# A change to a kernel

A Trainium2 kernel in raw Bass. Each change is traced through the code before it is run; then its result is given, and at the end why.

## The inputs

From the reference program:

~~~python
kernel_name = 'mk_decoder_preln_d1_seqx_r4_df1a2f'
~~~

The reference program's inputs, by name, type and shape:

~~~text
x: float32 [2, 512, 1024]
ctx_4096: float32 [2, 1024, 1024]
L0_attn_Wq: float32 [4096, 1024]
L0_attn_Wk_down: float32 [256, 1024]
L0_attn_Wv_down: float32 [256, 1024]
L0_attn_Wk_up: float32 [1024, 256]
L0_attn_Wv_up: float32 [1024, 256]
L0_attn_Wo: float32 [1024, 4096]
L0_xattn_x1_scale: float32 [1]
L0_xattn_x1_zp: float32 [1]
L0_xattn_x2_scale: float32 [1]
L0_xattn_x2_zp: float32 [1]
L0_ffn_A_w: float32 [512, 1024]
L0_ffn_B_w: float32 [1024, 512]
L0_ffn_Wq_w: float32 [16, 1024]
L0_ffn_keys: float32 [64, 16]
~~~

## The kernel

This version passes the check below. Parts that the changes do not touch are left out, as marked.

~~~python
from contextlib import ExitStack
import concourse.bass as bass
from concourse import mybir
ALU = mybir.AluOpType
ACT = mybir.ActivationFunctionType
F32 = mybir.dt.float32
F16 = mybir.dt.float16
BF16 = mybir.dt.bfloat16
P = 128
BATCH, SEQ, DIM = 2, 512, 1024
TOK = BATCH * SEQ
TT = TOK // P
KT = DIM // P
HEADS, KV_HEADS, HD = 32, 8, 128
GROUP = HEADS // KV_HEADS
LAT = HD // 4
QT = SEQ // P
HALF = 512
CTX_K, CTX_N = 1024, 1024
EXPERTS, RANK, TOP_K, ROUTER = 64, 8, 16, 16
BOTTLE = EXPERTS * RANK
BT = BOTTLE // P
EPS = 1e-5
S_H = 2.0 ** 8
S_W = 2.0 ** 8
# ... lines 26 to 29 left out
S_P = 2.0 ** 8
S_O = 2.0 ** 6
LAT_OUT = S_LAT / (S_H * S_W)
# ... lines 33 to 39 left out
S_AT = {3: 0, 2: 4 * P, 0: 7 * P, 1: 8 * P}
# ... lines 41 to 43 left out
O_AT = {q: (QT - 1 - q) * P for q in range(QT)}
PV_BANK = 5
WO_BANK = (6, 7)
DOWN_BANK = (4, 5, 6, 7)
# ... lines 48 to 51 left out
FFN_OUT = (32 / TOP_K) / (S_Z * S_W)
# ... lines 53 to 56 left out
CTX_CHUNKS = BATCH * CTX_K // P
TURN_BANK = 0
X_BANK = (1, 2)
H_BANK = (3, 4)
# ... lines 61 to 67 stand in the diff
WO_CHUNKS = 2 * TT
WO_STEP = 4
# ... lines 70 to 84 left out
CYCLES = 2 * KV_HEADS - 1
# ... lines 86 to 88 left out
KV_ORDER = tuple(range(1, KV_HEADS)) + (0,)
# ... lines 90 to 99 left out
def wo_span(first, u):
    if u >= UNITS - 2:
        return 0, 0, range(WO_STEP * (u - UNITS + 2), WO_STEP * (u - UNITS + 3))
    if first:
        return 0, 0, range(0)
    if u < 2:
        return 0, 1, range(WO_STEP * (u + 2), WO_STEP * (u + 3))
    return 1, 1, range(WO_STEP * (u - 2), WO_STEP * (u - 1))
# ... lines 108 to 114 stand in the diff
def kind_of(g):
    if not isinstance(g, int):
        return "mid"
    return {0: "first", KV_HEADS - 1: "last"}.get(g, "mid")
SIDE = 3
B_PIECES = 2 * BT
def decoder_layer(nc, x, ctx_in, wq, wdown, wup, wo, a_w, b_w, router_w, keys, quant, ctx_whole, b_whole, kv_whole, out):
# ... lines 122 to 124 left out
    def sem(name):
        return ctx.enter_context(nc.semaphore(name))
    with ctx:
        ps = ctx.enter_context(nc.psum_tensor("ps", [P, 8, HALF], F32))
        x_sb = sb("x_sb", [P, TT, DIM], F32)
# ... lines 130 to 132 left out
        wq_in = sb("wq_in", [P, 4, HALF], F32)
        wq_sb = sb("wq_sb", [P, 4, 2, HALF], F16)
        q_tmp = sb("q_tmp", [P, 4, SEQ], F32)
        wo_in = sb("wo_in", [P, 2, DIM], F32)
# ... lines 137 to 143 left out
        ident = sb("ident", [P, P], F32)
# ... lines 145 to 154 left out
        ident_b = sb("ident_b", [P, P], BF16)
# ... lines 156 to 164 left out
        both_scales = sb("both_scales", [P, 1], F32)
        shift = sb("shift", [P, 2], F32)
        shift_scaled = sb("shift_scaled", [P, 3], F32)
        ones = sb("ones", [P, P], F16)
        ctx_sum = sb("ctx_sum", [P, BATCH, CTX_N], F16)
# ... lines 170 to 181 left out
        a_sb = flat(h_b[:, 4:6, :, :, :]).rearrange("p (m n d) -> p m n d", m=2, n=KT // 2)
        b_parts = (flat(h_b[:, 6:7, :, :, :]).rearrange("p (g n) -> p g n", n=HALF),
                   o_t[:, 0:2, :, :].rearrange("p a b c -> p (a b c)").rearrange("p (g n) -> p g n", n=HALF))
# ... lines 185 to 192 stand in the diff
        r_q = mask[0:2 * ROUTER, 2 * P:4 * P].rearrange("p (a n) -> p a n", a=2)
        ctx_q = flat(h_b[:, 0:4, :, :, :]).bitcast(BF16).rearrange("p (b k n) -> p b k n", b=BATCH, k=KT)
        x_q = prob_t[:, :, 0, 0:KT, :].rearrange("p a k n -> p a (k n)").bitcast(BF16)
        x_qt = q_t[:, 0:2, :, :].rearrange("p a b c -> p a (b c)").bitcast(BF16)
        z_t = q_t[:, 2:4, :, :].rearrange("p a b c -> p a b c")
        h3 = (k_t[:, :, :].rearrange("p a b -> p (a b)").bitcast(F32),
# ... lines 199 to 205 stand in the diff
                return b12
            return h_b[:, H_BLOCK[{(0, 0): "B11", (0, 1): "B21", (1, 1): "B22"}[b, j]], :, :, :]
# ... lines 208 to 215 left out
        ctx_loaded = [sem(f"ctx_loaded{n}") for n in range(BATCH)]
# ... lines 217 to 221 left out
        kv_stored = [sem(f"kv_stored{n}") for n in range(2)]
        k_loaded = sem("k_loaded")
# ... lines 224 to 230 stand in the diff
        prob_normed = sem("prob_normed")
        var_done = sem("var_done")
# ... lines 233 to 236 left out
        wq_lo = sem("wq_lo")
        wo_lo = sem("wo_lo")
        up_lo = sem("up_lo")
# ... lines 240 to 248 left out
        up_hi = sem("up_hi")
# ... lines 250 to 260 left out
        ctx_summed = sem("ctx_summed")
# ... lines 262 to 264 left out
        x_qt_copied = sem("x_qt_copied")
# ... lines 266 to 273 left out
        x_rounded = sem("x_rounded")
        column_read = sem("column_read")
        x_added = sem("x_added")
# ... lines 277 to 280 left out
        z_gated = sem("z_gated")
        zt_lo = sem("zt_lo")
        out_done = sem("out_done")
        x_turned = sem("x_turned")
        column_done = sem("column_done")
        x_done = sem("x_done")
# ... lines 287 to 290 left out
        z_turned = sem("z_turned")
        out_full = sem("out_full")
# ... lines 293 to 299 left out
        wo_read = sem("wo_read")
# ... lines 301 to 305 left out
        combined = sem("combined")
# ... lines 307 to 309 left out
        def latent_views(b, hp, half, j):
            bank = ps[:, DOWN_BANK[hp], :]
            src = bank[64 * half:64 * half + 64, :].rearrange("p (t i j) -> p i j t", i=4, j=2)[:, :, j, :]
            at = b * SEQ + 64 * (2 * hp + half)
            return src, [lat[64 * j:64 * j + 64, part, :, at:at + 64] for part in range(2)]
# ... lines 315 to 318 left out
        def _(sp):
            sp.dma_start(x_sb[:, 0, :], x[0]).then_inc(x_loaded[0], 16)
            for n in range(DOWN):
                sp.dma_start(x_sb[:, n + 1, :], x[n + 1]).then_inc(x_loaded[n + 1], 16)
# ... lines 323 to 329 stand in the diff
            for n in range(2):
                sp.dma_start(keys_sb[n * ROUTER:(n + 1) * ROUTER, :], keys[:, :]).then_inc(router_loaded, 16)
            def load_wq(place, head):
                half = place % 2
                sp.dma_start(wq_in[:, place, :], wq[head][:, half * HALF:(half + 1) * HALF]).then_inc(wq_loaded[place], 16)
            for place in range(4):
                load_wq(place, place // 2)
            def load_wo(h):
                j = h[1] % 2
                sp.wait_ge(wo_lo, DOWN + 4 * h[0] + h[1] - 1)
                sp.dma_start(wo_in[:, j, :], wo[4 * h[0] + h[1]]).then_inc(wo_loaded[j], 16)
            def load_a(n):
                if n < 2:
                    sp.wait_ge(wq_lo, 7 * (CYCLES - 1) + 11)
                else:
                    sp.wait_ge(wq_lo, 7 * (CYCLES - 1) + 11 + n - 1)
                sp.dma_start(wq_in[:, 2 * (n % 2):2 * (n % 2) + 2, :].rearrange("p a b -> p (a b)"), a_w[:, n, :])\
                    .then_inc(a_loaded[n % 2], 16)
            def refill_wq(g, u):
                m = 2 * g + u // PAIR_UNITS
                head = 4 * g + 2 * (u // PAIR_UNITS) + 4
                if u % PAIR_UNITS == 1:
                    sp.wait_ge(wq_summed, 4 * m + 4)
                    sp.wait_ge(wq_lo, 7 * m + 8)
                    load_wq(A11, head)
                    load_wq(A21, head + 1)
                if u % PAIR_UNITS == 2:
                    sp.wait_ge(wq_lo, 7 * m + 10)
                    load_wq(A22, head + 1)
                if u % PAIR_UNITS == 3:
                    sp.wait_ge(wq_lo, 7 * m + 11)
# ... lines 361 to 378 left out
            def load_ctx(b):
                sp.wait_ge(prod_done, 7 * CYCLES)
                sp.wait_ge(ctx_stored, 16 * KT * (b + 1))
                sp.dma_start(ctx_q[:, b, :, :], ctx_whole[b * KT:(b + 1) * KT].rearrange("c p n -> p c n"))\
                    .then_inc(ctx_loaded[b], 16)
            def load_b_part(part):
                sp.wait_ge(b_stored, 16 * B_PIECES)
                if part == 0:
                    sp.wait_ge(prod_done, 7 * CYCLES)
                else:
                    sp.wait_ge(wo_done, LAST_WO + 2 * WO_STEP)
                sp.dma_start(b_parts[part], b_whole[:, :, part * HALF:(part + 1) * HALF].rearrange("g p n -> p g n"))\
                    .then_inc(b_loaded[part], 16)
            def load_k(g):
                sp.wait_ge(scores_done, 3 * UNITS * g)
                sp.sem_inc(sp_passed)
                sp.dma_start(k_t[:, :, :].rearrange("p a b -> p (a b)"), kv_whole[g][:, 0:2 * TOK]).then_inc(k_loaded, 16)
# ... lines 396 to 410 left out
            def group(g):
                first, last = kind_of(g) == "first", kind_of(g) == "last"
                for u in range(UNITS):
                    if not (first and u == 0):
# ... lines 415 to 420 stand in the diff
                    if u == 1 and not first:
                        load_v(g)
                    if not last:
# ... lines 424 to 434 left out
                    if u == 5:
                        store_b(g)
                        load_chunk(g, 1)
                        if last:
                            load_a(2)
                    if u == 6:
                        load_wo((g, 3))
                        if last:
# ... lines 443 to 455 stand in the diff
                        load_wq(place, 2 + place // 2)
                sp.wait_ge(gen_read, 2 * DOWN + 4 * (n + 1))
                sp.dma_start(kv_whole[KV_ORDER[n]], kv_stage[:, n % 2, :, :, :].rearrange("p a b c -> p (a b c)"))\
# ... lines 459 to 461 left out
            for n in range(2):
                sp.dma_start(wo_in[:, n, :], wo[n]).then_inc(wo_loaded[n], 16)
# ... lines 464 to 472 left out
            for t in range(TT):
                sp.wait_ge(out_done, 2 * t + 2)
                sp.dma_start(out[t], x_sb[:, t, :]).then_inc(stored, 16)
            sp.wait_ge(stored, 16 * TT)
        @block.gpsimd
        def _(pool):
            nc.gpsimd.memset(ident[:, :], 0.0).then_inc(consts, 1)
            nc.gpsimd.memset(mask[:, :], 0.0).then_inc(consts, 1)
            nc.gpsimd.memset(minus_half[:, :], -0.5).then_inc(consts, 1)
            nc.gpsimd.memset(ones[:, :], 1.0).then_inc(consts, 1)
            nc.gpsimd.memset(ctx_sum[:, :, :], 0.0).then_inc(ctx_summed, 1)
# ... lines 484 to 492 left out
            def part_sums(n):
# ... lines 494 to 502 left out
                for i, (place, left_, op, right) in enumerate(chain):
# ... lines 504 to 508 left out
                    at = q_tmp[:, place, :]
                    nc.gpsimd.tensor_tensor(at, at if left_ is None else left_, right, op).then_inc(t_op, 1)
# ... lines 511 to 595 left out
        def _(act):
            def split_hi(dst, src, signal, scale):
                nc.scalar.activation(dst, src, ACT.Copy, scale=scale).then_inc(signal, 1)
# ... lines 599 to 655 left out
            def latent_hi(b, hp):
                act.wait_ge(gen_done, b * DOWN + hp + 1)
                for half in range(2):
                    for j in range(2):
                        src, (hi, _) = latent_views(b, hp, half, j)
                        ins = nc.scalar.activation(hi, src, ACT.Copy, scale=LAT_OUT)
                ins.then_inc(gen_hi, 1)
# ... lines 663 to 674 left out
            for t in range(TT):
# ... lines 676 to 680 left out
                    ln1_apply(t + 2)
# ... lines 682 to 691 stand in the diff
            up_split(0)
# ... lines 693 to 695 left out
            split_hi(router_sb[:, :, 0, :], router_in[:, :].rearrange("p (k r) -> p k r", r=ROUTER), router_hi, S_W)
# ... lines 697 to 734 left out
            def a_split(n):
                act.wait_ge(a_loaded[n % 2], 16 * (n // 2 + 1))
                act.wait_ge(prod_done, 7 * CYCLES)
# ... lines 738 to 776 left out
            def exponentials(g, n):
                act.wait_ge(scores_read, UNITS * g + n + 1)
                for q in range(QT):
                    at = prob[:, n % 2, S_AT[q]:S_AT[q] + (q + 1) * P]
                    ins = nc.scalar.activation(at, at, ACT.Exp, bias=neg_max[:, n % 2, q:q + 1],
                                               scale=SOFTMAX, accum_out=row_sum[:, n % 2, q:q + 1])
                ins.then_inc(exp_done, 1)
            def group(g):
                first, last = kind_of(g) == "first", kind_of(g) == "last"
# ... lines 786 to 830 left out
            def scale_rows(t):
                act.wait_ge(ln2_done, t + 1)
                if t >= 2:
                    act.wait_ge(x_rounded, t - 1)
                nc.scalar.activation(hn[:, t % 2, :], x_sb[:, t, :], ACT.Identity, bias=x_bias[:, t:t + 1],
                                     scale=x_scale[:, 1, t:t + 1]).then_inc(x_affine, 1)
            def sum_rows(t):
                act.wait_ge(x_rounded, t + 1)
                nc.scalar.activation(side_out[:, t % 2, :], x_q[:, t % 2, :], ACT.Identity, scale=shift_scaled[:, 1:2],
                                     accum_out=row_term[:, t:t + 1]).then_inc(row_summed, 1)
            act.wait_ge(ctx_stored, 16 * CTX_CHUNKS)
# ... lines 842 to 851 stand in the diff
                    nc.scalar.activation(r_q[:, t % 2, :], ps[0:2 * ROUTER, SMALL_BANK, R_COL:R_COL + P], ACT.Copy,
                                         scale=ROUTER_OUT).then_inc(r_copied, 1)
                if 0 <= i < TT:
                    act.wait_ge(rstd3_done, i + 1)
                    if i >= 2:
# ... lines 857 to 866 stand in the diff
                    nc.scalar.activation(score[:, t % 2, :], ps[:, SMALL_BANK, S_COL:S_COL + EXPERTS], ACT.Copy)\
                        .then_inc(s_copied, 1)
# ... lines 869 to 874 stand in the diff
                    for j in range(2):
# ... lines 876 to 878 left out
                        split_hi(h3_t[:, i % 2, 0, j * HALF:(j + 1) * HALF], ps[:, H_BANK[j], :], h3_hi, S_H)
                if 0 <= i - 1 < TT:
                    t = i - 1
                    act.wait_ge(z_turned, t + 1)
                    split_hi(z_t[:, t % 2, 0, :], ps[:, ZT_BANK, :], zt_hi, 1.0)
        @block.vector
        def _(dve):
            newtons = [0]
            def link(ins):
                newtons[0] += 1
                ins.then_inc(newton, 1)
                dve.wait_ge(newton, newtons[0])
            def split_lo(dst, src, hi, signal, scale):
                nc.vector.scalar_tensor_tensor(dst, src, scale, hi, ALU.mult, ALU.subtract).then_inc(signal, 1)
            variances = [0]
            def ln_stats(k, t):
                n = k * TT + t
                for j in range(2):
                    ins = nc.vector.bn_stats(stats[:, n, j, :], x_sb[:, t, j * HALF:(j + 1) * HALF])
                link(ins)
                link(nc.vector.bn_aggr(mean_var[:, n, :], stats[:, n, :, :].rearrange("p a b -> p (a b)")))
                nc.vector.tensor_scalar(var_eps[:, n:n + 1], mean_var[:, n, 1:2], EPS, None, ALU.add).then_inc(var_done, 1)
# ... lines 901 to 910 left out
            def ln1_rstd(t, turn):
                link(ln_rstd(0, t, turn))
                nc.vector.scalar_tensor_tensor(ln_bias[:, t:t + 1], mean_var[:, t, 0:1], -1.0, rstd1[:, 2, t:t + 1],
                                               ALU.mult, ALU.mult).then_inc(rstd_done, 1)
# ... lines 915 to 918 left out
            nc.vector.tensor_copy(ident_b[:, :], ident[:, :]).then_inc(newton, 1)
# ... lines 920 to 925 left out
            def latent_lo(b, hp):
                dve.wait_ge(gen_hi, b * DOWN + hp + 1)
                for half in range(2):
                    for j in range(2):
                        src, (hi, lo) = latent_views(b, hp, half, j)
                        ins = nc.vector.scalar_tensor_tensor(lo, src, LAT_OUT, hi, ALU.mult, ALU.subtract)
                ins.then_inc(gen_read, 1)
# ... lines 933 to 951 left out
            def block_split(place, slot, number):
                dve.wait_ge(wq_hi, number)
# ... lines 954 to 960 stand in the diff
            plain_block(0)
            plain_block(1)
            dve.wait_ge(router_hi, 1)
            split_lo(router_sb[:, :, 1, :], router_in[:, :].rearrange("p (k r) -> p k r", r=ROUTER), router_sb[:, :, 0, :],
                     router_lo, S_W)
# ... lines 966 to 968 left out
            link(nc.vector.tensor_tensor(both_scales[:, :], quant_sb[:, 0:1], quant_sb[:, 2:3], ALU.mult))
# ... lines 970 to 1043 left out
            def wo_add(number, bank, c):
                dve.wait_ge(wo_done, number)
                t, half = c // 2, c % 2
                at = x_sb[:, t, half * HALF:(half + 1) * HALF]
                nc.vector.scalar_tensor_tensor(at, ps[:, bank, :], WO_OUT, at, ALU.mult, ALU.add).then_inc(wo_read, 1)
# ... lines 1049 to 1052 left out
            def maxima(g, u):
                if not (isinstance(g, int) and g == 0 and u < 2):
                    dve.wait_ge(p_lo, UNITS * g + u - 1)
                for i, tiles in enumerate(S_BANKS):
                    dve.wait_ge(scores_done, 3 * (UNITS * g + u) + i + 1)
                    dve.sem_inc(dve_passed)
                    for q in tiles:
                        width = (q + 1) * P
                        at = S_AT[q]
                        ins = nc.vector.tensor_tensor_reduce(
# ... lines 1063 to 1065 left out
                ins.then_inc(max_done, 1)
                dve.wait_ge(max_done, UNITS * g + u + 1)
                nc.vector.tensor_scalar(neg_max[:, u % 2, :], row_max[:, u % 2, :], -SOFTMAX, None,
                                        ALU.mult).then_inc(scores_read, 1)
# ... lines 1070 to 1077 left out
            def group(g):
                first, last = kind_of(g) == "first", kind_of(g) == "last"
                for u in range(UNITS):
# ... lines 1081 to 1118 left out
                        for unit in STEP_UNITS[s]:
                            q_part(g, u, unit)
# ... lines 1121 to 1137 stand in the diff
                    number = LAST_WO + 2 * WO_STEP + c + 1
                    wo_add(number, PAIR1_BANK[c % 8], c)
                    for t in range(STEPS_AHEAD):
                        if c == 2 * t + 1:
                            dve.wait_ge(wo_read, number)
# ... lines 1143 to 1147 left out
            def a_split(n):
                dve.wait_ge(wq_hi, 7 * (CYCLES - 1) + 11 + n + 1)
# ... lines 1150 to 1154 left out
            def ctx_round(g, n):
                if kind_of(g) != "first":
                    dve.wait_ge(ctx_stored, 16 * (2 * g + n - 1))
                    dve.wait_ge(ctx_summed, 2 * g + n)
                dve.wait_ge(ctx_clipped, 2 * g + n + 1)
                nc.vector.tensor_scalar(side_out[:, n, :], side_in[:, :], ROUND, -(ROUND + CENTRE),
                                        ALU.add, ALU.add).then_inc(side_read, 1)
# ... lines 1162 to 1164 left out
            def quantise_apply(t, turn):
# ... lines 1166 to 1170 left out
                nc.vector.scalar_tensor_tensor(x_bias[:, t:t + 1], mean_var[:, n, 0:1], x_scale[:, 0, t:t + 1],
                                               quant_sb[:, 1:2], ALU.mult, ALU.add).then_inc(ln2_done, 1)
            def quantise_end(t):
                at = hn[:, t % 2, :]
                dve.wait_ge(x_affine, t + 1)
                link(nc.vector.tensor_scalar(at, at, QMAX, 0.0, ALU.min, ALU.max))
                if t >= 2:
                    dve.wait_ge(x_turned, t - 1)
                    dve.wait_ge(row_summed, t - 1)
                nc.vector.tensor_scalar(x_q[:, t % 2, :], at, ROUND, -(ROUND + CENTRE), ALU.add, ALU.add)\
                    .then_inc(x_rounded, 1)
            group(0)
            with dve.Fori(1, KV_HEADS - 1) as g:
# ... lines 1184 to 1205 stand in the diff
                    dve.wait_ge(x_done, t + 1)
# ... lines 1207 to 1213 stand in the diff
                    turn3 = ln_stats(2, t)
                if i + STEPS_AHEAD < TT:
                    turn2 = quantise_start(i + STEPS_AHEAD)
                if i < TT:
                    n = 2 * TT + i
# ... lines 1219 to 1230 stand in the diff
                    link(nc.vector.max(best[:, t % 2, 0, :], score[:, t % 2, :]))
                    nc.vector.tensor_scalar(neg_best[:, t % 2:t % 2 + 1], best[:, t % 2, 0, 0:1], -1.0, None, ALU.mult)\
# ... lines 1233 to 1240 left out
                    if t >= 1:
                        dve.wait_ge(z_turned, t)
                    nc.vector.scalar_tensor_tensor(
                        gated.rearrange("p (e r) -> p e r", r=RANK),
                        ps[:, Z_BANK, :].rearrange("p (e r) -> p e r", r=RANK), Z_OUT,
                        gate[:, t % 2, :].unsqueeze(2).to_broadcast([P, EXPERTS, RANK]), ALU.mult, ALU.mult)\
                        .then_inc(z_gated, 1)
                    link(nc.vector.reciprocal(gate_inv[:, t:t + 1], gate_sum[:, t:t + 1]))
# ... lines 1249 to 1254 stand in the diff
                        at = slice(j * HALF, (j + 1) * HALF)
                        dve.wait_ge(out_full, 2 * t + j + 1)
                        nc.vector.scalar_tensor_tensor(x_sb[:, t, at], ps[:, X_BANK[j], :], gate_scale[:, t:t + 1],
                                                       x_sb[:, t, at], ALU.mult, ALU.add).then_inc(out_done, 1)
                if i < TT:
                    for j in range(2):
                        at = slice(j * HALF, (j + 1) * HALF)
# ... lines 1262 to 1268 left out
        def _(pe):
            PASSES = ((0, 0), (0, 1), (1, 0))
            def split_product(out_, pairs, start=True, stop=True):
                n = 0
                for lhs, rhs in pairs:
                    for i, j in PASSES:
                        ins = nc.tensor.matmul(out_, lhs(i), rhs(j), start=start and n == 0,
                                               stop=stop and n == 3 * len(pairs) - 1)
                        n += 1
                return ins
            pe.wait_ge(consts, 6)
            def columns(t):
                pe.wait_ge(ln_done, t + 1)
                for j in range(2):
                    if t >= 2:
                        pe.wait_ge(ht_lo, 2 * (t - 2) + j + 1)
                    for k in range(4):
                        at = (4 * j + k) * P
                        ins = nc.tensor.transpose(ps[:, 2 * (t % 2) + j, k * P:(k + 1) * P],
                                                  hn[:, t % 2, at:at + P], ident[:, :])
                    ins.then_inc(ln_turned, 1)
            for t in range(2):
                columns(t)
            for pair in range(PAIRS):
                b, part = pair // 2, pair % 2
                at = part * 2 * P
                for hp in range(DOWN):
# ... lines 1296 to 1303 left out
                    ins = split_product(ps[:, DOWN_BANK[hp], part * 2 * P:(part + 1) * 2 * P],
# ... lines 1305 to 1307 left out
                    if part == 1:
                        ins.then_inc(gen_done, 1)
            def up_part(n, i, which, c):
                at = (2 * which + c) * HD
# ... lines 1312 to 1358 left out
            def wo_product(bank, pair, c):
                t, half = c // 2, c % 2
                at = t // QT * SEQ + O_AT[t % QT]
                split_product(ps[:, bank, :],
                              [(lambda i, n=n: o_t[:, n, i, at:at + P],
                                lambda j, n=n: wo_sb[:, n, j, half * HALF:(half + 1) * HALF])
                               for n in (2 * pair, 2 * pair + 1)]).then_inc(wo_done, 1)
# ... lines 1366 to 1370 left out
            def wo_chunk(g, u, i):
# ... lines 1372 to 1376 left out
                else:
                    pe.wait_ge(wo_read, wo_number(g, u, i) - 2)
                wo_inputs(g - before, pair, chunks[i])
                wo_product(WO_BANK[i % 2], pair, chunks[i])
            def outputs(g, n):
# ... lines 1382 to 1391 left out
                for k in range(QT):
                    tiles = QT - max(k, 1)
                    ins = split_product(ps[:, PV_BANK, 0:tiles * P],
# ... lines 1395 to 1397 left out
                ins.then_inc(pv_done, 1)
            def scores(g, u):
# ... lines 1400 to 1411 left out
                for tiles in S_BANKS:
                    for q in tiles:
                        at, width = S_AT[q], (q + 1) * P
                        ins = split_product(ps[:, at // HALF, at % HALF:at % HALF + width],
                                            [(lambda i: q_t[:, q_slot(half, unit), i, q * P:(q + 1) * P],
                                              lambda j: k_t[:, j, b * SEQ:b * SEQ + width])])
                    ins.then_inc(scores_done, 1)
            def group(g):
                first = kind_of(g) == "first"
                for u in range(UNITS):
# ... lines 1422 to 1426 left out
                    if not (kind_of(g) == "last" and u >= PAIR_UNITS):
# ... lines 1428 to 1432 left out
            with pe.Fori(1, KV_HEADS - 1) as g:
                group(g)
# ... lines 1435 to 1494 stand in the diff
                    if t == 0:
                        pe.wait_ge(router_lo, 1)
                        pe.wait_ge(wq_lo, 7 * (CYCLES - 1) + 11 + KT // 2)
                    if t >= 1:
                        pe.wait_ge(s_copied, t)
                    for n in range(2 * KT):
                        k, part = n // 2, n % 2
                        ins = nc.tensor.matmul(ps[0:2 * ROUTER, SMALL_BANK, R_COL:R_COL + P],
                                               router_sb[:, k, :, :].rearrange("p a r -> p (a r)"),
                                               h3_t[:, t % 2, part, k * P:(k + 1) * P],
# ... lines 1505 to 1530 stand in the diff
                    nc.tensor.matmul(ps[:, SMALL_BANK, S_COL:S_COL + EXPERTS], r_q[:, t % 2, :], keys_sb[:, :],
                                     start=True, stop=True).then_inc(s_done, 1)
                if 0 <= i - 2 < TT:
                    t = i - 2
                    pe.wait_ge(zt_lo, t + 1)
                    if t == 0:
# ... lines 1537 to 1547 stand in the diff
                        if i >= 1:
                            pe.wait_ge(h3_lo, 2 * (i - 1) + j + 1)
                        for k in range(4):
                            at = j * HALF + k * P
# ... lines 1552 to 1565 stand in the diff
    down = down.reshape(DOWN, P, KT, P).transpose(0, 3, 2, 1)
    ups = [w.reshape(KV_HEADS, HD, 2, P).transpose(0, 3, 2, 1) for w in (Wk_up, Wv_up)]
    return {
        "x": c(x.reshape(TT, P, DIM)),
        "ctx": c(ctx_4096.reshape(CTX_CHUNKS, P, CTX_N)),
        "wq": c(Wq.reshape(HEADS, HD, KT, P).transpose(0, 3, 2, 1).reshape(HEADS, P, KT * HD)),
        "wdown": c(down.reshape(DOWN, P, KT * P)),
        "wup": c(np.stack(ups, 2).reshape(KV_HEADS, P, 4 * HD)),
# ... lines 1574 to 1592 left out
    b_whole = nc.dram_tensor("b_parts", (B_PIECES, P, 2 * HALF), F16, kind="Internal").ap()
# ... lines 1594 to 1599 left out
~~~

## The check

Each version is built for the chip and then run in the instruction-level simulator with its race detector on. The run must end, and the outputs must be finite and agree with the reference within bounds. A version can fail by a data race, a semaphore race, a deadlock, NaN or inf, wrong values, a read of memory that it has not written, or a refusal by the build. The simulator fills memory that was never written with NaN and refuses most reads of bytes that still belong to an earlier tile.

## Change 1, to the kernel above

~~~diff
--- before.py
+++ after.py
@@ -61,7 +61,10 @@
 Z_BANK = 5
 SMALL_BANK = 6
 ZT_BANK = 7
-COLUMN_BANK = (X_BANK, (Z_BANK, ZT_BANK))
+COLUMN_BANK = (3, 4)
+SECOND_X_BANK = (Z_BANK, ZT_BANK)
+def x_banks(t):
+    return SECOND_X_BANK if t == 1 else X_BANK
 R_COL, S_COL = 0, P
 STEPS_AHEAD = 2
 UNITS = GROUP * BATCH
@@ -108,7 +111,6 @@
 def wo_number(g, u, i):
     return UNITS * WO_STEP * g + WO_STEP * u + i - (UNITS - 2) * WO_STEP + 1
 LAST_WO = wo_number(KV_HEADS - 1, UNITS, 0) - 1
-PAIR0_BANK = (6, 7, 3, 4)
 PAIR1_BANK = (0, 1, 2, PV_BANK, 6, 7, 3, 4)
 def last_reader(bank):
     return LAST_WO + 2 * WO_STEP + max(c for c in range(WO_CHUNKS) if PAIR1_BANK[c % 8] == bank) + 1
@@ -185,8 +187,8 @@
         b12 = wo_in[:, :, :].rearrange("p a b -> p (a b)").bitcast(F16).rearrange("p (m k n) -> p m k n", m=2, k=KT // 2)
         kv_stage = wo_sb[:, :, :, :].rearrange("p a b c -> p (a b c)").rearrange("p (n c m t) -> p n c m t", n=2, c=2, m=2)
         turned = flat(prob_t[:, :, :, :, :])
-        up_in = turned[:, 0:2048].bitcast(F32).rearrange("p (n d) -> p n d", n=2)
-        up = turned[:, 2048:4096].rearrange("p (n m d) -> p n m d", n=2, m=2)
+        up_in = turned[:, 0:3072].bitcast(F32).rearrange("p (n d) -> p n d", n=3)
+        up = turned[:, 3072:5120].rearrange("p (n m d) -> p n m d", n=2, m=2)
         spare = q_tmp[:, 1, :]
         score, weight, gate = (spare[:, n * P:(n + 1) * P].rearrange("p (a e) -> p a e", a=2) for n in range(3))
         left = mask[:, 0:4 * EXPERTS].rearrange("p (a b e) -> p a b e", a=2, b=2)
@@ -199,7 +201,7 @@
               v_sb[:, :, :, :, :].rearrange("p a b c d -> p (a b c d)").bitcast(F32))
         h3_t = wq_sb[:, :, :, :].rearrange("p a b c -> p (a b c)").rearrange("p (t m n) -> p t m n", t=2, m=2)
         gated = q_tmp[:, 0, :]
-        column_term = wo_in
+        column_term = wq_in[:, :, :].rearrange("p a b -> p (a b)").rearrange("p (b n) -> p b n", b=BATCH)
         down_in = o_t[:, :, :, :].rearrange("p a b c -> p a (b c)").bitcast(F32)
         def h_block(b, j):
             if (b, j) == (1, 0):
@@ -224,7 +226,7 @@
         v_loaded = sem("v_loaded")
         down_loaded = [sem(f"down_loaded{n}") for n in range(DOWN)]
         wo_loaded = [sem(f"wo_loaded{n}") for n in range(2)]
-        up_loaded = [sem(f"up_loaded{n}") for n in range(2)]
+        up_loaded = [sem(f"up_loaded{n}") for n in range(3)]
         stored = sem("stored")
         consts = sem("consts")
         pow_done = sem("pow_done")
@@ -323,7 +325,7 @@
                 sp.dma_start(down_in[:, n, :], wdown[n]).then_inc(down_loaded[n], 16)
             for t in range(DOWN + 1, TT):
                 sp.dma_start(x_sb[:, t, :], x[t]).then_inc(x_loaded[t], 16)
-            for n in range(2):
+            for n in range(3):
                 sp.dma_start(up_in[:, n, :], wup[KV_ORDER[n]]).then_inc(up_loaded[n], 16)
             sp.dma_start(quant_sb[:, :], quant[0, :].partition_broadcast(P)).then_inc(quant_loaded, 16)
             sp.dma_start(router_in[:, :], router_w[:, :]).then_inc(router_loaded, 16)
@@ -415,6 +417,8 @@
                         if u == 0:
                             store_ctx(g - 1, 1)
                             load_chunk(g, 0)
+                        if u == 7 and not last:
+                            load_k(g + 1)
                         turn(g, u - 1)
                     if u == 0 and not first:
                         load_wo((g, 0))
@@ -443,13 +447,11 @@
                             load_a(3)
                     if u == 7 and last:
                         load_ctx(0)
-                    if u == 7 and not last:
-                        load_k(g + 1)
             load_chunk(0, 0)
             for n in range(KV_HEADS - 1):
-                if n + 2 < KV_HEADS:
+                if n + 3 < KV_HEADS:
                     sp.wait_ge(up_lo, n + 1)
-                    sp.dma_start(up_in[:, n % 2, :], wup[KV_ORDER[n + 2]]).then_inc(up_loaded[n % 2], 16)
+                    sp.dma_start(up_in[:, n % 3, :], wup[KV_ORDER[n + 3]]).then_inc(up_loaded[n % 3], 16)
                 if n == 4:
                     for place in range(4):
                         sp.wait_ge(wq_lo, place + 1)
@@ -682,10 +684,10 @@
                 if t + 1 < DOWN:
                     down_hi(t + 1)
             def up_split(n):
-                act.wait_ge(up_loaded[n % 2], 16 * (n // 2 + 1))
+                act.wait_ge(up_loaded[n % 3], 16 * (n // 3 + 1))
                 if n >= 2:
                     act.wait_ge(gen_done, kv_done(4 * (n - 2) + 3))
-                split_hi(up[:, n % 2, 0, :], up_in[:, n % 2, :], up_hi, S_W)
+                split_hi(up[:, n % 2, 0, :], up_in[:, n % 3, :], up_hi, S_W)
             def plain_block(place):
                 act.wait_ge(wq_loaded[place], 16)
                 block_split(place, wq_in[:, place, :], place)
@@ -842,10 +844,14 @@
             act.wait_ge(ctx_summed, CTX_CHUNKS + 1)
             for t in range(STEPS_AHEAD):
                 scale_rows(t)
+            def copy_turned(t):
+                act.wait_ge(x_turned, t + 1)
+                nc.scalar.activation(x_qt[:, t % 2, :], ps[:, TURN_BANK, :].bitcast(BF16), ACT.Copy).then_inc(x_qt_copied, 1)
+            copy_turned(0)
             sum_rows(0)
-            for i in range(-1, TT + STEPS_AHEAD):
-                if 0 <= i and i + 1 < TT:
-                    sum_rows(i + 1)
+            copy_turned(1)
+            sum_rows(1)
+            for i in range(0, TT + STEPS_AHEAD):
                 if 0 <= i - 1 < TT:
                     t = i - 1
                     act.wait_ge(r_done, t + 1)
@@ -857,10 +863,8 @@
                         act.wait_ge(h3_turned, 2 * (i - 1))
                     nc.scalar.activation(h3[i % 2], x_sb[:, i, :], ACT.Identity, bias=h3_bias[:, i:i + 1],
                                          scale=rstd1[:, 2, 2 * TT + i:2 * TT + i + 1]).then_inc(h3_done, 1)
-                if 0 <= i + 1 < TT:
-                    t = i + 1
-                    act.wait_ge(x_turned, t + 1)
-                    nc.scalar.activation(x_qt[:, t % 2, :], ps[:, TURN_BANK, :].bitcast(BF16), ACT.Copy).then_inc(x_qt_copied, 1)
+                if 1 <= i and i + 1 < TT:
+                    copy_turned(i + 1)
                 if 0 <= i - 1 < TT:
                     t = i - 1
                     act.wait_ge(s_done, t + 1)
@@ -869,6 +873,8 @@
                     act.wait_ge(best_done, t + 1)
                     nc.scalar.activation(weight[:, t % 2, :], score[:, t % 2, :], ACT.Exp, bias=neg_best[:, t % 2:t % 2 + 1])\
                         .then_inc(weighted, 1)
+                if 1 <= i and i + 1 < TT:
+                    sum_rows(i + 1)
                 if 0 <= i < TT - STEPS_AHEAD:
                     scale_rows(i + STEPS_AHEAD)
                 if 0 <= i < TT:
@@ -954,7 +960,7 @@
                 split_lo(wq_sb[:, slot, 1, :], place, wq_sb[:, slot, 0, :], wq_lo, S_W)
             def up_split(n):
                 dve.wait_ge(up_hi, n + 1)
-                split_lo(up[:, n % 2, 1, :], up_in[:, n % 2, :], up[:, n % 2, 0, :], up_lo, S_W)
+                split_lo(up[:, n % 2, 1, :], up_in[:, n % 3, :], up[:, n % 2, 0, :], up_lo, S_W)
             def plain_block(place):
                 block_split(wq_in[:, place, :], place, place + 1)
             up_split(0)
@@ -1121,17 +1127,26 @@
                     if s == 3 and not last:
                         block(1, g, u)
             def pair0_add(i):
-                wo_add(LAST_WO + i + 1, PAIR0_BANK[i % 4], 2 * WO_STEP + i)
+                wo_add(LAST_WO + i + 1, WO_BANK[i % 2], 2 * WO_STEP + i)
+            def column_add(b):
+                for j in range(2):
+                    dve.wait_ge(column_done, 2 * b + j + 1)
+                    nc.vector.tensor_scalar(column_term[:, b, j * HALF:(j + 1) * HALF], ps[:, COLUMN_BANK[j], :],
+                                            shift_scaled[:, 0:1], shift_scaled[:, 2:3], ALU.mult, ALU.add)\
+                        .then_inc(column_read, 1)
             def last_outputs():
                 g = KV_HEADS - 1
                 for i in range(WO_STEP):
                     if i == 2:
                         p_split(g, UNITS - 1)
                     pair0_add(i)
+                column_add(0)
                 wo_split(g, 3)
                 o_split(g, UNITS - 2)
                 for i in range(WO_STEP, 2 * WO_STEP):
                     pair0_add(i)
+                    if i == WO_STEP + 1:
+                        column_add(1)
                 o_split(g, UNITS - 1)
                 turns = {}
                 for c in range(WO_CHUNKS):
@@ -1184,22 +1199,15 @@
                 group(g)
             group(KV_HEADS - 1)
             last_outputs()
-            def column_add(b):
-                for j in range(2):
-                    dve.wait_ge(column_done, 2 * b + j + 1)
-                    nc.vector.tensor_scalar(column_term[:, b, j * HALF:(j + 1) * HALF], ps[:, COLUMN_BANK[b][j], :],
-                                            shift_scaled[:, 0:1], shift_scaled[:, 2:3], ALU.mult, ALU.add)\
-                        .then_inc(column_read, 1)
             def fold(t):
                 b = t // QT
                 dve.wait_ge(x_affine, t + 1)
                 dve.wait_ge(row_summed, t + 1)
-                dve.wait_ge(column_read, 2 * (b + 1))
+                dve.wait_ge(column_read, 4)
                 nc.vector.scalar_tensor_tensor(x_sb[:, t, :], column_term[:, b, :], row_term[:, t:t + 1], x_sb[:, t, :],
                                                ALU.add, ALU.add).then_inc(x_folded, 1)
             for i in range(TT + STEPS_AHEAD):
                 if i == 0:
-                    column_add(0)
                     fold(0)
                 if i < TT:
                     t = i
@@ -1207,7 +1215,7 @@
                     dve.wait_ge(x_folded, t + 1)
                     for j in range(2):
                         at = slice(j * HALF, (j + 1) * HALF)
-                        ins = nc.vector.scalar_tensor_tensor(x_sb[:, t, at], ps[:, X_BANK[j], :], both_scales[:, :],
+                        ins = nc.vector.scalar_tensor_tensor(x_sb[:, t, at], ps[:, x_banks(t)[j], :], both_scales[:, :],
                                                              x_sb[:, t, at], ALU.mult, ALU.add)
                     ins.then_inc(x_added, 1)
                     dve.wait_ge(x_added, t + 1)
@@ -1219,12 +1227,8 @@
                     link(ln_rstd(2, i, turn3))
                     nc.vector.scalar_tensor_tensor(h3_bias[:, i:i + 1], mean_var[:, n, 0:1], -1.0, rstd1[:, 2, n:n + 1],
                                                    ALU.mult, ALU.mult).then_inc(rstd3_done, 1)
-                    if i == 0:
-                        column_add(1)
                 if i + STEPS_AHEAD < TT:
                     quantise_apply(i + STEPS_AHEAD, turn2)
-                if i + 1 < TT:
-                    fold(i + 1)
                 if 0 <= i - 1 < TT:
                     t = i - 1
                     dve.wait_ge(s_copied, t + 1)
@@ -1249,6 +1253,8 @@
                     link(nc.vector.tensor_scalar(gate_scale[:, t:t + 1], gate_inv[:, t:t + 1], FFN_OUT, None, ALU.mult))
                 if i + STEPS_AHEAD < TT:
                     quantise_end(i + STEPS_AHEAD)
+                if i + 1 < TT:
+                    fold(i + 1)
                 if 0 <= i - 2 < TT:
                     t = i - 2
                     for j in range(2):
@@ -1435,60 +1441,91 @@
             group(KV_HEADS - 1)
             def pair0_chunk(i):
                 number = LAST_WO + i + 1
-                if i < 2:
-                    pe.wait_ge(wo_read, number - 2)
-                elif i < 4:
-                    pe.wait_ge(combined, 7 * CYCLES)
-                else:
-                    pe.wait_ge(wo_read, number - 4)
+                pe.wait_ge(wo_read, number - 2)
                 wo_inputs(KV_HEADS - 1, 0, 2 * WO_STEP + i)
-                wo_product(PAIR0_BANK[i % 4], 0, 2 * WO_STEP + i)
+                wo_product(WO_BANK[i % 2], 0, 2 * WO_STEP + i)
             def pair1_chunk(c):
                 if c < 3:
                     pe.wait_ge(scores_read, UNITS * KV_HEADS)
                 elif c == 3:
                     pe.wait_ge(o_lo, UNITS * KV_HEADS)
+                elif c < 6:
+                    pe.wait_ge(wo_read, LAST_WO + c + 3)
                 elif c < 8:
-                    pe.wait_ge(wo_read, LAST_WO + c + 1)
+                    pe.wait_ge(column_read, 4)
                 else:
                     pe.wait_ge(wo_read, LAST_WO + 2 * WO_STEP + c - 8 + 1)
                 wo_inputs(KV_HEADS - 1, 1, c)
                 wo_product(PAIR1_BANK[c % 8], 1, c)
+            def column_sums(b):
+                pe.wait_ge(ctx_summed, KT * (b + 1) + 1)
+                if b == 0:
+                    pe.wait_ge(combined, 7 * CYCLES)
+                    pe.wait_ge(wq_lo, 7 * (CYCLES - 1) + 11 + KT // 2)
+                else:
+                    pe.wait_ge(column_read, 2)
+                for j in range(2):
+                    nc.tensor.matmul(ps[:, COLUMN_BANK[j], :], ones[:, :], ctx_sum[:, b, j * HALF:(j + 1) * HALF],
+                                     start=True, stop=True).then_inc(column_done, 1)
+            def turn_x(t):
+                pe.wait_ge(x_rounded, t + 1)
+                if t == 0:
+                    pe.wait_ge(wo_read, last_reader(TURN_BANK))
+                if t >= 1:
+                    pe.wait_ge(x_qt_copied, t)
+                if t >= 2:
+                    pe.wait_ge(x_done, t - 1)
+                for k in range(KT):
+                    ins = nc.tensor.transpose(ps[:, TURN_BANK, :].bitcast(BF16)[:, k * P:(k + 1) * P],
+                                              x_q[:, t % 2, k * P:(k + 1) * P], ident_b[:, :])
+                ins.then_inc(x_turned, 1)
+            def x_product(t):
+                b = t // QT
+                pe.wait_ge(x_qt_copied, t + 1)
+                if t < 2:
+                    pe.wait_ge(wo_read, max(last_reader(bank) for bank in x_banks(t)))
+                if t % QT == 0:
+                    pe.wait_ge(ctx_loaded[b], 16)
+                for j in range(2):
+                    if t >= 3:
+                        pe.wait_ge(out_done, 2 * (t - 3) + j + 1)
+                    if t == 2:
+                        pe.wait_ge(x_added, 1)
+                    for k in range(KT):
+                        ins = nc.tensor.matmul(ps[:, x_banks(t)[j], :], x_qt[:, t % 2, k * P:(k + 1) * P],
+                                               ctx_q[:, b, k, j * HALF:(j + 1) * HALF], start=k == 0, stop=k == KT - 1)
+                ins.then_inc(x_done, 1)
             for i in range(WO_STEP):
                 pair0_chunk(i)
+            column_sums(0)
             outputs(KV_HEADS - 1, UNITS - 2)
             for i in range(WO_STEP, 2 * WO_STEP):
                 pair0_chunk(i)
+                if i == WO_STEP:
+                    column_sums(1)
             outputs(KV_HEADS - 1, UNITS - 1)
             for c in range(WO_CHUNKS):
                 pair1_chunk(c)
-            def column_sums(b):
-                pe.wait_ge(ctx_summed, KT * (b + 1) + 1)
-                for j in range(2):
-                    nc.tensor.matmul(ps[:, COLUMN_BANK[b][j], :], ones[:, :], ctx_sum[:, b, j * HALF:(j + 1) * HALF],
-                                     start=True, stop=True).then_inc(column_done, 1)
-            for i in range(-1, TT + STEPS_AHEAD):
-                if i == 0:
-                    pe.wait_ge(wo_read, max(last_reader(bank) for bank in X_BANK))
-                    column_sums(0)
-                if 0 <= i < TT:
-                    t, b = i, i // QT
-                    pe.wait_ge(x_qt_copied, t + 1)
-                    if t == 0:
-                        pe.wait_ge(wo_read, LAST_WO + 2 * WO_STEP + WO_CHUNKS)
-                    if t == 0:
-                        pe.wait_ge(column_read, 2)
-                    if t % QT == 0:
-                        pe.wait_ge(ctx_loaded[b], 16)
-                    for j in range(2):
-                        if t >= 3:
-                            pe.wait_ge(out_done, 2 * (t - 3) + j + 1)
-                        for k in range(KT):
-                            ins = nc.tensor.matmul(ps[:, X_BANK[j], :], x_qt[:, t % 2, k * P:(k + 1) * P],
-                                                   ctx_q[:, b, k, j * HALF:(j + 1) * HALF], start=k == 0, stop=k == KT - 1)
-                    ins.then_inc(x_done, 1)
-                    if t == 0:
-                        column_sums(1)
+                if c == WO_CHUNKS - 4:
+                    turn_x(0)
+            turn_x(1)
+            x_product(0)
+            x_product(1)
+            def out_product(t, j):
+                split_product(ps[:, X_BANK[j], :],
+                              [(lambda n, k=k: z_t[:, t % 2, n, k * P:(k + 1) * P],
+                                lambda m, k=k: b_parts[m][:, 2 * k + j, :]) for k in range(BT)]
+                              ).then_inc(out_full, 1)
+            def turn_z(t):
+                pe.wait_ge(z_gated, t + 1)
+                if t >= 1:
+                    pe.wait_ge(zt_lo, t)
+                for k in range(BT):
+                    ins = nc.tensor.transpose(ps[:, ZT_BANK, k * P:(k + 1) * P], gated[:, k * P:(k + 1) * P], ident[:, :])
+                ins.then_inc(z_turned, 1)
+            for i in range(TT + STEPS_AHEAD):
+                if 2 <= i < TT:
+                    x_product(i)
                 if 0 <= i - 1 < TT:
                     t = i - 1
                     pe.wait_ge(h3_lo, 2 * t + 2)
@@ -1505,26 +1542,15 @@
                                                start=n == 0, stop=n == 2 * KT - 1)
                     ins.then_inc(r_done, 1)
                     if t == 0:
-                        pe.wait_ge(column_read, 4)
+                        pe.wait_ge(x_added, 2)
                     if t >= 1:
                         pe.wait_ge(z_gated, t)
                     split_product(ps[:, Z_BANK, :],
                                   [(lambda n, k=k: h3_t[:, t % 2, n, k * P:(k + 1) * P],
                                     lambda m, k=k: a_sb[:, m, k // 2, (k % 2) * HALF:(k % 2 + 1) * HALF]) for k in range(KT)]
                                   ).then_inc(z_done, 1)
-                if 0 <= i + 1 < TT:
-                    t = i + 1
-                    pe.wait_ge(x_rounded, t + 1)
-                    if t == 0:
-                        pe.wait_ge(wo_read, last_reader(TURN_BANK))
-                    if t >= 1:
-                        pe.wait_ge(x_qt_copied, t)
-                    if t >= 2:
-                        pe.wait_ge(x_done, t - 1)
-                    for k in range(KT):
-                        ins = nc.tensor.transpose(ps[:, TURN_BANK, :].bitcast(BF16)[:, k * P:(k + 1) * P],
-                                                  x_q[:, t % 2, k * P:(k + 1) * P], ident_b[:, :])
-                    ins.then_inc(x_turned, 1)
+                if 2 <= i + 1 < TT:
+                    turn_x(i + 1)
                 if 0 <= i - 1 < TT:
                     t = i - 1
                     pe.wait_ge(r_copied, t + 1)
@@ -1537,11 +1563,7 @@
                         for part in range(2):
                             pe.wait_ge(b_loaded[part], 16)
                     pe.wait_ge(x_added, min(i + 1, TT))
-                    for j in range(2):
-                        split_product(ps[:, X_BANK[j], :],
-                                      [(lambda n, k=k: z_t[:, t % 2, n, k * P:(k + 1) * P],
-                                        lambda m, k=k: b_parts[m][:, 2 * k + j, :]) for k in range(BT)]
-                                      ).then_inc(out_full, 1)
+                    out_product(t, 0)
                 if 0 <= i < TT:
                     pe.wait_ge(h3_done, i + 1)
                     for j in range(2):
@@ -1552,14 +1574,12 @@
                             ins = nc.tensor.transpose(ps[:, H_BANK[j], k * P:(k + 1) * P], h3[i % 2][:, at:at + P],
                                                       ident[:, :])
                         ins.then_inc(h3_turned, 1)
-                if 0 <= i - 1 < TT:
-                    t = i - 1
-                    pe.wait_ge(z_gated, t + 1)
-                    if t >= 1:
-                        pe.wait_ge(zt_lo, t)
-                    for k in range(BT):
-                        ins = nc.tensor.transpose(ps[:, ZT_BANK, k * P:(k + 1) * P], gated[:, k * P:(k + 1) * P], ident[:, :])
-                    ins.then_inc(z_turned, 1)
+                if i == TT:
+                    turn_z(TT - 1)
+                if 0 <= i - 2 < TT:
+                    out_product(i - 2, 1)
+                if 0 <= i - 1 < TT - 1:
+                    turn_z(i - 1)
 def layouts(np, x, ctx_4096, Wq, Wk_down, Wv_down, Wk_up, Wv_up, Wo, A_w, B_w, Wq_w, keys):
     c = np.ascontiguousarray
     down = np.stack([Wk_down.reshape(KV_HEADS, LAT, DIM), Wv_down.reshape(KV_HEADS, LAT, DIM)], 1)
~~~

### Trace

1. Hunks in order.
- Bank constants: `COLUMN_BANK = (3, 4)`, `x_banks(t)` gives (5, 7) for t == 1 and (1, 2) otherwise; `PAIR0_BANK` goes.
- `up_in` grows to three slots, `up` moves to 3072:5120 of `turned`, `up_loaded` gets three semaphores; SP, ACT and DVE index by `n % 3`.
- `column_term` moves from `wo_in` to `wq_in`.
- SP: `load_k(g + 1)` moves ahead of `turn(g, 6)`.
- ACT: two copies and two row sums ahead of the loop; later `sum_rows` after the gate exponential.
- DVE: `pair0_add` on banks 6/7, `column_add` inside `last_outputs`, `fold` waits `column_read` 4 and moves after `quantise_end`.
- PE: `column_sums` among pair-0 chunks, `turn_x(0)` after chunk 12, two `x_product`s before the loop, `out_product` halves and `turn_z` reordered.

2. `up_in` slots. 3072 F16 elements are 1536 F32, three slots of 512, and one head is `4 * HD` = 512. `up` takes 2·2·512 = 2048, ending at 5120. `S_AT` ends at 8P + 2P = 10 tiles; two buffers, two parts and ten tiles would make 5120, an exact fit, but the `prob_t` shape line is left out. SP at n=0 waits `up_lo` 1 and loads head 3 into slot 0; at n=4, `up_lo` 5 and head 7 into slot 1. ACT waits `16 * (n // 3 + 1)`: n=3 gives 32 on semaphore 0, n=7 gives 48 on semaphore 1, whose loads are n=1, 4, 7. The counts match. Because `up_lo` follows `up_hi`, both readers are finished before a slot is refilled. The two `up` slots keep their `gen_done` wait.

3. Can `load_k` before `turn(g, 6)` block what it waits for? It waits for `scores_done` 24(g+1), so for scores(g,7). `maxima(g, 7)` waits `p_lo` 8g+6, units 0 to 5. The tail shows outputs 6 and 7 of the last group after its loop, so outputs lag by two units, and outputs(g,5) needs turn 5, issued at u=6. Nothing printed makes scores(g,7) need turn 6 or the u=7 refill. The PE body is partly left out, so this remains a residual risk. The K buffer is still overwritten only after every score of g.

4. `wq_in` as `column_term`. Flat it is 2048 F32, viewed as 2 × 1024, the shape indexed. Its last tenants are the four `load_a` loads in the two halves. `column_sums(0)` waits `wq_lo, 7 * (CYCLES - 1) + 11 + KT // 2`, four splits past +11, matching `a_split(n)` with n=0..3. Each low split follows its high split, and DVE writes only after `column_done`, so the write is ordered behind both readers. Where DVE calls `a_split` is left out; the a loads at u ≤ 6 fit calls inside the last group.

5. Pair-0 and column banks. `pair0_chunk(0)` on bank 6 waits `LAST_WO - 1`, its previous user; chunk 1 on bank 7 waits `LAST_WO`; chunk 7 waits `LAST_WO + 6`, which is add 5 on bank 7. Pair 1, c=4 on bank 6 waits `LAST_WO + 7`, the read of chunk 6; c=5 waits `LAST_WO + 8`. For c=6,7 on banks 3,4 the wait is `column_read` 4. `combined` 7·CYCLES guards banks 3,4 before the first column matmul, the wait that `PAIR0_BANK` users had. Column batch 1 waits `column_read` 2.

6. Does this interleaving cycle? PE runs chunks 0–3, sums 0, outputs 6, chunk 4, sums 1, chunks 5–7. DVE runs adds 0–3, `column_add(0)`, splits, adds 4, 5, `column_add(1)`, adds 6, 7. Chunk 5 needs add 3, already past; sums 1 needs `column_read` 2, issued before `o_split(6)`. `column_add(1)` needs sums 1, issued before chunk 5. No cycle. `ctx_summed` 17 comes from GpSimd on chunks loaded by u=5.

7. `turn_x(0)` after c=12 waits `x_rounded` 1 and `wo_read` through c=8 (bank 0). Would DVE round tile 0 only after all 16 adds, that would lock, since chunks 13–15 lie behind it. The printed start is `if c == 2 * t + 1`, so tile 0 starts at c=1, with a `turns` dictionary shared between later steps. Where `quantise_end(0)` stands is left out; a position inside the loop by c=12 suits the structure but is not shown. Bank 0 has no later pair-1 user.

8. `x_product(0)` waits readers c=9, 10. `x_product(1)` on banks 5, 7 waits max(c=11, c=13), so `wo_read` +14. That also covers bank 6 (c=12, +13), replacing the removed all-chunks wait for the router matmul. Banks 3, 4 are read by adds 14, 15, before DVE produces `rstd3_done` 1, which precedes `h3_done` and the transposes. Z matmul t=0 waits `x_added` 2, so bank 5 is drained; `turn_z(0)` on bank 7 waits `z_gated` 1, later on DVE than `x_added` 2.

9. X banks in the loop. t=2 waits `x_added` 1; `out_product(0, 0)` waits `x_added` 3; t=3 waits `out_done` j+1; t=7 waits `out_done` 9 and 10. At i=8, out(6) follows out(5) with no x product between: `zt_lo` 7 is needed, and its DVE step is in a left-out place, printed order suggesting the end of iteration 7 after out(5). The same holds at i=9 with `zt_lo` 8.

10. Trip i=0: `fold(0)` needs `row_summed` 1, behind `copy_turned(0)`, behind `turn_x(0)`. `quantise_end(2)` needs `x_affine` 3, and ACT's `scale_rows(2)` needs `ln2_done` 3 and `x_rounded` 1. Then `fold(1)` runs. Trip i=1: ACT's `copy_turned(2)` waits `x_turned` 3, issued by PE after the Z matmul, whose `x_added` 2 is available. `sum_rows(2)` needs `x_rounded` 3 from i=0, comes before `scale_rows(3)`, and feeds `fold(2)` at the end of DVE's trip. Trip i=2: `x_folded` 3 lets DVE add tile 2, giving `x_added` 3.

11. Slots. Copy 2 overwrites `x_qt` slot 0 only after `turn_x(2)` has seen `x_done` 1. Fold of tile t waits `x_affine` t+1, so quantisation has read the old row. At i=8 `turn_z(7)` precedes `out_product(6, 1)`: z slot 1 is refilled while slot 0 is read, and out(5) of slot 1 was issued earlier. The PSUM page of the Trainium skill states that matmuls complete in program order, which closes it. DVE's `out_full` 14 wait comes after `z_gated` 8, so no cycle.

12. Operands: `column_add` has one PSUM input and two F32 scalars of one tensor; the column matmuls write 512 F32, one bank. Both are legal.

13. Every printed count agrees. The riskiest new access is `column_add` writing `wq_in`, closed by the `wq_lo` wait in `column_sums(0)`. The residual danger is a deadlock through left-out positions (steps 3 and 7). The forecast is a pass.

Verdict before the run: it passes the check (chance of passing: 82 in 100).

### Result

The version passed the check.

## Why change 1 passed

A near version deadlocked:

~~~text
DeadlockException: Deadlock detected!
simulate(): machine quiescent with 26 timeline(s) still parked — deadlock:
  core 0 I-1227: parked on SemWait { wait: SyncWait { sync_type: semaphore, id: 140, ant_name: Some("var_done"), wait_mode: sem_ge_imm, wait_value: Some(15), wait_reg: None }, receive_overhead_ns: 35 }
  core 0 I-2181: parked on SemWait { wait: SyncWait { sync_type: semaphore, id: 188, ant_name: Some("best_done"), wait_mode: sem_ge_imm, wait_value: Some(1), wait_reg: None }, receive_overhead_ns: 8 }
[cut]
~~~

From that version to this one:

~~~diff
--- before.py
+++ after.py
@@ -1230,6 +1230,4 @@
                 if i + STEPS_AHEAD < TT:
                     quantise_apply(i + STEPS_AHEAD, turn2)
-                if i + 1 < TT:
-                    fold(i + 1)
                 if 0 <= i - 1 < TT:
                     t = i - 1
@@ -1256,4 +1254,6 @@
                 if i + STEPS_AHEAD < TT:
                     quantise_end(i + STEPS_AHEAD)
+                if i + 1 < TT:
+                    fold(i + 1)
                 if 0 <= i - 2 < TT:
                     t = i - 2
~~~

The easiest break was trip i=1 of the last loop. ACT now issues `sum_rows(i + 1)` after the gate exponential, which waits `act.wait_ge(best_done, t + 1)`. So `row_summed` 3 comes only after `best_done` 1, which DVE posts in its own trip i=1. DVE's `fold(2)` waits `dve.wait_ge(row_summed, t + 1)`, that is 3. The version holds because `fold(i + 1)` stands after the best/gate block and `quantise_end`: DVE posts `best_done` 1 before it waits. Trip i=0 is free, since `sum_rows(0)` and `sum_rows(1)` precede the ACT loop.

The near version kept `fold(i + 1)` ahead of that block. DVE waits for `row_summed` 3, ACT waits for `best_done` 1, and each queue is in order. I-2181 is parked on exactly `best_done` 1. I-1227 waits `var_done` 15; the next statistics are likely those of trip i=2, never reached. No DVE line is printed, so the message does not name `fold(2)`; the diff points to it, since the place of `fold(i + 1)` is all that differs and `fold(1)` needs only row sums made ahead of the ACT loop.

The kernel before the change also folded early, but its `sum_rows(i + 1)` opened the ACT trip, ahead of the exponential. The rule, that in-order queues must not wait on each other's later work, comes from the code; the PSUM page calls the ScalarE and VectorE queues strict FIFO.

On a chip. No chip run of this version is shown, and a pass in the simulator leaves that open.

The trace in hindsight. The forecast was right. Step 10 decided it: it ran trip i=1 and placed `sum_rows(2)` before `fold(2)` "at the end of DVE's trip". It never said that `sum_rows(2)` now sits behind `best_done` 1, the edge that deadlocks the near version, and step 13 ranked the `wq_in` write as riskiest instead. Recounted, no wait, slot or count is false; only step 2 misnames two loads, since its "head 3" and "head 7" are places in `KV_ORDER`, which hold heads 4 and 0. Steps 2 (shape of `prob_t`), 3 (PE group body), 4 (DVE calls of `a_split`), 7 (place of `quantise_end(0)`) and 9 (DVE's `zt_lo`) rested on left-out lines. The pass settles the doubts of steps 3 and 7 about a lock, and in the simulator those of steps 2, 4 and 9.

To carry over. When a producer on one in-order queue is moved behind a wait on a second engine, check that the second engine's wait for that producer stands after the increment which the first wait needs, in the first trip not covered by work done ahead of the loop.
